# A change to a kernel

A Trainium2 kernel in raw Bass. Each change is traced through the code before it is run; then its result is given, and at the end why.

## The inputs

The reference program's inputs, by name, type and shape:

~~~text
L0_attn_hidden_states: float32 [4, 512, 512]
L0_attn_q_weight: float32 [512, 512]
L0_attn_q_scale: float32 [512]
L0_attn_k_weight: float32 [128, 512]
L0_attn_k_scale: float32 [128]
L0_attn_v_weight: float32 [128, 512]
L0_attn_v_scale: float32 [128]
L0_attn_o_weight: float32 [512, 512]
L0_attn_o_scale: float32 [512]
L0_ffn_w1: float32 [1792, 512]
L0_ffn_mean_w1: float32 [1792, 512]
L0_ffn_w2: float32 [512, 1792]
L0_ffn_mean_w2: float32 [512, 1792]
L0_ffn_w3: float32 [1792, 512]
L0_ffn_mean_w3: float32 [1792, 512]
~~~

## The kernel

This version passes the check below. Parts that the changes do not touch are left out, as marked.

~~~python
import numpy as np
import concourse.bass as bass
from concourse import mybir
from contextlib import ExitStack
FP32 = mybir.dt.float32
FP32R = mybir.dt.float32r
BF16 = mybir.dt.bfloat16
I32 = mybir.dt.int32
ALU = mybir.AluOpType
ACT = mybir.ActivationFunctionType
AX = mybir.AxisListType
P = 128
BATCH, SEQ, HID = 4, 512, 512
HEADS, KV_HEADS = 32, 8
HEAD_DIM = HID // HEADS
REP = HEADS // KV_HEADS
GROUPS = BATCH * KV_HEADS
INTER = 1792
KT = HID // P
TT = SEQ // P
NT = BATCH * TT
IT = INTER // P
QT, KTILE, VTILE, OT = 0, 4, 5, 6
WTILES = 10
# ... lines 25 to 27 left out
GUARD = 1e6
# ... lines 29 to 31 left out
def positive(eng, sem, value):
    if not isinstance(value, int) or value > 0:
        eng.wait_ge(sem, value)
def settle(eng):
    eng.nop(nofuse=True)
class Chain:
    def __init__(self, eng, sem):
        self.eng, self.sem, self.base, self.k, self.saved = eng, sem, 0, 0, 0
    def link(self, ins):
        ins.then_inc(self.sem, 1)
        self.k += 1
        self.eng.wait_ge(self.sem, self.base + self.k)
    def enter(self, i, per):
        self.saved, self.per = self.base + self.k, per
        self.base, self.k = self.saved + i * per, 0
    def leave(self, times):
        assert self.k == self.per, (self.k, self.per)
        self.base, self.k = self.saved + times * self.per, 0
def decoder_layer(nc, x, q_w, q_s, k_w, k_s, v_w, v_s, o_w, o_s, w1, m1, w2, m2, w3, m3, out):
    ctx = ExitStack()
    def sem(name):
        return ctx.enter_context(nc.semaphore(name))
    def sems(name, n):
        return [sem(f"{name}{i}") for i in range(n)]
    def region(scope):
        return lambda name, shape, dt=FP32: scope.enter_context(nc.sbuf_tensor(name, shape, dt))
    q_dram = nc.dram_tensor("q_parts", [GROUPS, 2, HEAD_DIM, REP, SEQ], FP32, kind="Internal").ap()
    k_dram = nc.dram_tensor("k_stack", [GROUPS, 4 * HEAD_DIM, SEQ], FP32, kind="Internal").ap()
    fac_dram = nc.dram_tensor("factors", [2, WTILES, P], FP32, kind="Internal").ap()
    att_dram = nc.dram_tensor("attended", [GROUPS // 4, TT, P, 4 * 64], FP32, kind="Internal").ap()
    x1_dram = nc.dram_tensor("residual", [NT, P, HID], FP32, kind="Internal").ap()
    keep = region(ctx)
    ident = keep("ident", [P, P])
# ... lines 65 to 79 stand in the diff
        scl = sb("scl", [P, WTILES])
        wstat = sb("wstat", [P, 6, WTILES])
        stats = sb("stats", [P, NT, 6])
# ... lines 83 to 89 stand in the diff
        q_hi = sb("q_hi", [P, 5, SEQ], FP32R)
# ... lines 91 to 98 stand in the diff
        k_slot = [sb(f"k_slot{s}", [STACK, SEQ], FP32R) for s in range(4)]
        v_slot = [sb(f"v_slot{s}", [P, TT, 32]) for s in range(2)]
        probs = [sb(f"probs{s}", [P, REP, SEQ]) for s in range(2)]
        nmx = [sb(f"nmx{s}", [P, REP * TT]) for s in range(2)]
        shift = [sb(f"shift{s}", [REP * TT, 2, P], FP32R) for s in range(2)]
# ... lines 104 to 129 stand in the diff
        mn = [sb(f"mn{p}", [P, 3, HID]) for p in range(2)]
        sg = [sb(f"sg{p}", [P, 3, HID]) for p in range(2)]
        dsum = sb("dsum", [P, 3, IT])
        dtot = sb("dtot", [P, 3])
# ... lines 134 to 149 stand in the diff
    w_in = sems("w_in", 3)
    scl_in = sem("scl_in")
# ... lines 152 to 157 left out
    fac_in = sem("fac_in")
# ... lines 159 to 161 left out
    xn_ok = sems("xn_ok", 2)
    xT_ok = sems("xT_ok", 2)
    xh_ok = sems("xh_ok", 2)
    xl_ok = sems("xl_ok", 2)
# ... lines 166 to 169 left out
    ql_ok = sem("ql_ok")
    part_out = sems("part_out", 5)
# ... lines 172 to 179 stand in the diff
    vs_ok = sem("vs_ok")
    s_mm = sem("s_mm")
# ... lines 182 to 185 left out
    shift_in = sems("shift_in", 4)
# ... lines 187 to 190 left out
    uT_ok = sem("uT_ok")
    rec_ok = sem("rec_ok")
# ... lines 193 to 198 stand in the diff
    o_mm = sem("o_mm")
# ... lines 200 to 236 stand in the diff
    @block.sync
    def _(sp):
        for b in range(BATCH):
            sp.dma_start(x_sb[:, b * TT:(b + 1) * TT, :],
                         x[b].rearrange("(t p) c -> p t c", p=P)).then_inc(x_in[b], 16)
        sp.wait_ge(wstat_ok, 3)
# ... lines 243 to 251 stand in the diff
                for m in range(5):
                    for part, (src, ready) in enumerate(((q_hi, qh_ok), (q_lo, ql_ok))):
                        sp.wait_ge(ready, 5 * b + m + 1)
                        if m < 4:
                            for half_tile in range(2):
                                g = 8 * b + 2 * m + half_tile
                                dst = q_dram[bass.ds(g, 1), part].rearrange("o d j t -> (o j) d t")
                                rows = src[64 * half_tile:64 * half_tile + 64, m, :].bitcast(FP32)
                                sp.dma_start(dst, rows).then_inc(part_out[m], 16)
                        else:
                            for copy in range(2):
                                r = (2 * part + copy) * HEAD_DIM
                                dst = k_dram[bass.ds(8 * b, 8), r:r + HEAD_DIM, :]
                                sp.dma_start(dst, src[:, m, :].bitcast(FP32)).then_inc(part_out[m], 16)
        for m in range(5):
            sp.wait_ge(part_out[m], BATCH * 64)
        sp.wait_ge(v_ok, BATCH)
        sp.wait_ge(slot_init, 14)
        def load_group(g, s):
# ... lines 271 to 274 left out
            sp.dma_start(k_slot[s][0:SHIFT_ROW].bitcast(FP32),
                         k_dram[bass.ds(g, 1)].rearrange("o r t -> (o r) t")).then_inc(slot_in[s], 16)
        def load_shift(g, s):
            for part, ready in enumerate((sh_hi, sh_lo)):
                sp.wait_ge(ready, g + 1)
                sp.dma_start(q_slot[s][SHIFT_ROW + part:SHIFT_ROW + part + 1].bitcast(FP32).rearrange("o j (t c) -> o (j t) c", c=P),
                             shift[s % 2][:, part, :].bitcast(FP32)).then_inc(shift_in[s], 16)
        def store_att(i, s):
            sp.wait_ge(att_ok, 4 * i + s + 1)
# ... lines 284 to 288 left out
        def sp_steps(i, first=False, last=False):
            for s in range(4):
                g = 4 * i + s
                if not (last and s > 0):
                    positive(sp, t_mm, 16 * g)
# ... lines 294 to 296 left out
                if not (first and s == 0):
                    store_att(*((i, s - 1) if s else (i - 1, 3)))
        sp_steps(0, first=True)
        with sp.Fori(1, GROUPS // 4 - 1) as i:
            sp_steps(i)
        sp_steps(GROUPS // 4 - 1, last=True)
# ... lines 303 to 317 stand in the diff
                    e = 2 * i + p
                    sp.wait_ge(tile_done[p], 3 * (lap * (IT // 2) + i))
                    for k, (w, m) in enumerate(((w1, m1), (w3, m3))):
                        sp.dma_start(wn[p][:, k, :], w[bass.ds(e * P, P), :]).then_inc(wn_in[p], 16)
                        sp.dma_start(mn[p][:, k, :], m[bass.ds(e * P, P), :]).then_inc(wn_in[p], 16)
                    for w, dst in ((w2, wn), (m2, mn)):
# ... lines 324 to 338 stand in the diff
        pool.wait_ge(const_ok, 1)
        nc.gpsimd.affine_select(out=ident[:], in_=ident[:], compare_op=ALU.not_equal, fill=1.0, base=0,
                                pattern=[[-1, P]], channel_multiplier=1).then_inc(const_ok, 1)
        pool.wait_ge(const_ok, 2)
        nc.gpsimd.tensor_copy(ident16[:], ident[:]).then_inc(const_ok, 1)
# ... lines 344 to 346 left out
        pool.wait_ge(stat_ch, 2 * NT + 1)
# ... lines 348 to 356 left out
        pool.wait_ge(v_ok, BATCH)
        for m in range(5):
            pool.wait_ge(part_out[m], BATCH * 64)
# ... lines 360 to 364 left out
        def fill_values(g, s):
            settle(pool)
            nc.gpsimd.tensor_copy(v_slot[s][:, :, 0:HEAD_DIM],
                                  v_sb[:, bass.ds(g, 1), :, :].rearrange("p o t d -> p (o t) d")).then_inc(vs_ok, 1)
# ... lines 369 to 371 left out
        def pool_steps(base, first=False, last=False):
# ... lines 373 to 383 left out
                        fill_values(g + 1, (s + 1) % 2)
        pool_steps(0, first=True)
# ... lines 386 to 412 stand in the diff
        for src, t0, tiles in ((q_s, QT, 4), (k_s, KTILE, 1), (v_s, VTILE, 1), (o_s, OT, 4)):
            act.dma_start(scl[:, t0:t0 + tiles], src.rearrange("(t p) -> p t", p=P),
                          allow_slow_non_contiguous=True).then_inc(scl_in, 16)
        act.wait_ge(wstat_ok, 1)
        for m in range(WTILES):
# ... lines 418 to 420 left out
        with act.Fori(0, 2) as i:
            for p in range(2):
                b = 2 * i + p
                for kt in range(KT):
# ... lines 425 to 427 left out
                    nc.scalar.activation(xh[p][:, kt, :], BANK[kt], ACT.Copy).then_inc(xh_ok[p], 1)
# ... lines 429 to 436 left out
        act.wait_ge(v_ok, BATCH)
        def act_steps(base, first=False, last=False):
# ... lines 439 to 449 left out
        def copy_u(g):
            act.wait_ge(pv_mm, 4 * g + 4)
            positive(act, uT_ok, g)
            nc.scalar.activation(u_sb[:], BANK[6], ACT.Copy).then_inc(u_ok, 1)
        act_steps(0, first=True)
        with act.Fori(1, GROUPS // 4 - 1) as i:
            act_steps(4 * i)
        act_steps(GROUPS - 4, last=True)
# ... lines 458 to 472 stand in the diff
                act.wait_ge(wT_mm[p], 3 * i)
                nc.scalar.activation(sg[p][:], wn[p][:], ACT.Sign).then_inc(sg_ok[p], 1)
            for p in range(2):
                for k, dst in enumerate((w1T, w3T, w2T)):
# ... lines 477 to 502 stand in the diff
            dve.wait_ge(w_in[n], (16, 32, 16)[n])
            chain.link(v.tensor_reduce(wstat[:, 0, t0:t0 + tiles], w_nat[:, t0:t0 + tiles, :], AX.X, ALU.add,
                                       apply_absolute_value=True))
        chain.link(v.tensor_scalar(wstat[:, 1, :], wstat[:, 0, :], 1.0 / HID, 1e-8, ALU.mult, ALU.max))
        v.reciprocal(wstat[:, 2, :], wstat[:, 1, :]).then_inc(wstat_ok, 1)
        dve.wait_ge(scl_in, 64)
        chain.link(v.tensor_tensor(wstat[:, 5, :], wstat[:, 1, :], scl[:], ALU.mult))
        v.tensor_scalar(wstat[:, 3, :], wstat[:, 5, :], -FLT_MAX, FLT_MAX, ALU.max, ALU.min).then_inc(wstat_ok, 1)
        chain.link(v.tensor_scalar(wstat[:, 0, :], wstat[:, 5, :], 0.0, 0.0, ALU.mult, ALU.is_equal))
        v.tensor_scalar(wstat[:, 4, :], wstat[:, 0, :], -1.0, 1.0, ALU.mult, ALU.add).then_inc(wstat_ok, 1)
        for t in range(NT):
            dve.wait_ge(x_in[t // TT], 16)
            v.bn_stats(stats[:, t, :], x_sb[:, t, :]).then_inc(stat_ch, 1)
        for t in range(NT):
            dve.wait_ge(stat_ch, NT)
            v.bn_aggr(mv[:, t, :], stats[:, t, :]).then_inc(stat_ch, 1)
        dve.wait_ge(stat_ch, 2 * NT)
        v.tensor_scalar(ve[:], mv[:, :, 1], EPS, None, ALU.add).then_inc(stat_ch, 1)
        for m in range(WTILES):
            dve.wait_ge(sgnT_ok, m + 1)
            dst = signs[:, :, m * P:(m + 1) * P] if m < OT else signs_o[:, :, (m - OT) * P:(m - OT + 1) * P]
# ... lines 524 to 530 stand in the diff
                dve.wait_ge(xT_ok[p], 4 * i)
                v.tensor_scalar(xn[p][:, t, :], x_sb[:, bass.ds(tile, 1), :].rearrange("p o c -> p (o c)"),
# ... lines 533 to 539 stand in the diff
                for kt in range(KT):
                    dve.wait_ge(xh_ok[p], 4 * i + kt + 1)
                    v.tensor_tensor(xl[p][:, kt, :], BANK[kt], xh[p][:, kt, :].bitcast(FP32),
                                    ALU.subtract).then_inc(xl_ok[p], 1)
            for p in range(2):
                b = 2 * i + p
                for m in range(5):
# ... lines 547 to 551 left out
                    v.tensor_scalar(g_alt[:], y, GUARD, -GUARD, ALU.min, ALU.max)
                    chain.link(v.tensor_scalar(g_mask[:], y, wstat[:, 4, m:m + 1], 0.0, ALU.mult, ALU.is_equal))
                    settle(dve)
# ... lines 555 to 572 stand in the diff
                last.then_inc(v_ok, 1)
            chain.leave(2)
        for m in range(5):
            dve.wait_ge(part_out[m], BATCH * 64)
# ... lines 577 to 589 left out
        def split_shift(g, s, reused):
# ... lines 591 to 593 left out
            src = BANK[7][0:REP * TT, 0:P]
            v.tensor_scalar(shift[s % 2][:, 0, :], src, -SHIFT_MAX, SHIFT_MAX, ALU.max, ALU.min).then_inc(sh_hi, 1)
            dve.wait_ge(sh_hi, g + 1)
            v.scalar_tensor_tensor(shift[s % 2][:, 1, :], src, -SHIFT_MAX, shift[s % 2][:, 0, :].bitcast(FP32),
                                   ALU.max, ALU.subtract).then_inc(sh_lo, 1)
        def normalise(g, s, reused):
# ... lines 600 to 605 left out
            v.tensor_tensor(att[s % 2][:].rearrange("p t (j d) -> p (t j) d", d=HEAD_DIM), u[:, :, 0:HEAD_DIM],
                            u_rec[:].unsqueeze(2).to_broadcast([P, REP * TT, HEAD_DIM]), ALU.mult
                            ).then_inc(att_ok, 1)
        def dve_steps(i, first=False, last=False):
# ... lines 610 to 628 left out
        dve_steps(0, first=True)
        with dve.Fori(1, GROUPS // 4 - 1) as i:
            dve_steps(i)
        dve_steps(GROUPS // 4 - 1, last=True)
# ... lines 633 to 673 stand in the diff
                v.tensor_reduce(dsum[:, :, bass.ds(2 * i + p, 1)], wn[p][:], AX.X, ALU.add,
                                apply_absolute_value=True).then_inc(tile_done[p], 3)
        for p in range(2):
            dve.wait_ge(tile_done[p], 3 * (IT // 2))
        v.tensor_reduce(dtot[:], dsum[:], AX.X, ALU.add).then_inc(dtot_ok, 1)
        dve.wait_ge(ctot_mm, 1)
        v.tensor_scalar(coeff[:], BANK[7][:, 0:3], 1.0 / (INTER * HID), None, ALU.mult).then_inc(coeff_ok, 1)
        dve.wait_ge(coeff_ok, 1)
        with dve.Fori(0, IT // 2) as i:
            for p in range(2):
                dve.wait_ge(sg_ok[p], i + 1)
# ... lines 685 to 718 stand in the diff
            pe.wait_ge(sgn_ok, m + 1)
            positive(pe, signs_ok, m - 3)
            for kt in range(KT):
                last = tr(BANK[m % 4].bitcast(BF16)[:, kt * P:(kt + 1) * P], w_sgn[:, m, kt * P:(kt + 1) * P], ident16[:])
            last.then_inc(sgnT_ok, 1)
        pe.wait_ge(signs_ok, WTILES)
        with pe.Fori(0, 2) as i:
# ... lines 726 to 732 left out
            for p in range(2):
# ... lines 734 to 742 left out
                pe.wait_ge(vy_ok, b)
# ... lines 744 to 750 left out
        pe.wait_ge(v_ok, BATCH)
# ... lines 752 to 763 left out
        def transpose_maxima(g, s, before):
            pe.wait_ge(s_max, 8 * g + 8)
            positive(pe, att_ok, before)
            tr(BANK[7][0:REP * TT, 0:P], nmx[s % 2][:], ident[:]).then_inc(mT_ok, 1)
# ... lines 768 to 789 left out
        def pe_steps(i, first=False, last=False):
            for s in range(4):
                g = 4 * i + s
                for kt in range(TT):
# ... lines 794 to 804 left out
                    if kt == 2 and last and s == 3:
                        pe.wait_ge(att_ok, g - 1)
# ... lines 807 to 812 left out
        pe_steps(0, first=True)
        with pe.Fori(1, GROUPS // 4 - 1) as i:
            pe_steps(i)
        pe_steps(GROUPS // 4 - 1, last=True)
# ... lines 817 to 846 stand in the diff
                for k in range(3):
                    pe.wait_ge(tile_done[p], 3 * (IT // 2) + 3 * i + k + 1)
                    for t in range(TT):
                        last = tr(BANK[3 * p + k][:, t * P:(t + 1) * P], sg[p][:, k, t * P:(t + 1) * P], ident[:])
                    last.then_inc(wT_mm[p], 1)
        for p in range(2):
            pe.wait_ge(wT_ok[p], 3 * (IT // 2))
        pe.wait_ge(coeff_ok, 1)
        def three(o, lhs_hi, lhs_lo, rhs_hi, rhs_lo, first, final):
# ... lines 856 to 890 stand in the diff
        "L0_ffn_w1", "L0_ffn_mean_w1", "L0_ffn_w2", "L0_ffn_mean_w2", "L0_ffn_w3", "L0_ffn_mean_w3"]
_OUTS = [((BATCH, SEQ, HID), "float32")]
# ... lines 893 to 909 left out
~~~

## The check

Each version is built for the chip and then run in the instruction-level simulator with its race detector on. The run must end, and the outputs must be finite and agree with the reference within bounds. A version can fail by a data race, a semaphore race, a deadlock, NaN or inf, wrong values, a read of memory that it has not written, or a refusal by the build. The simulator fills memory that was never written with NaN and refuses most reads of bytes that still belong to an earlier tile. The race detector takes semaphore waits and drains, with what follows from them, as order. Queue order serves between TensorE's matmuls and transposes, except in the row-tile case below; on another engine it does not order a compute instruction's write after an earlier compute instruction's read, whatever the distance. It also counts as data races, when nothing orders them, two engines on one PSUM bank and 32-partition quadrant, reads included; two matmuls from different row tiles of one tiling mode into one bank and quadrant; and two Pool instructions in which different Q7 cores both read or both write the same 16 partitions, the cores being counted from each operand's start partition. A wait on an engine's compute instruction covers its earlier compute instructions. Most reads of SBUF or PSUM bytes last written under another tensor's name are refused, padding included.

## Change 1, to the kernel above

~~~diff
--- before.py
+++ after.py
@@ -65,15 +65,14 @@
     ident16 = keep("ident16", [P, P], BF16)
     half = keep("minus_half", [P, NT])
     ones = keep("ones", [P, P])
-    x2T = keep("x2T", [P, NT, SEQ])
+    signs_o = keep("signs_o", [P, KT, HID], FP32R)
+    fac_row = keep("fac_row", [P, 2, WTILES - VTILE, P])
     until_c = ExitStack()
     mid = region(until_c)
-    signs_o = mid("signs_o", [P, KT, HID], FP32R)
-    fac_row = mid("fac_row", [P, 2, WTILES, P])
-    x_sb = mid("x_sb", [P, NT, HID])
     v_sb = mid("v_sb", [P, GROUPS, TT, HEAD_DIM])
     with ExitStack() as scope:
         sb = region(scope)
+        x_sb = sb("x_sb", [P, NT, HID])
         w_nat = sb("w_nat", [P, WTILES, HID])
         w_sgn = sb("w_sgn", [P, WTILES, HID], BF16)
         signs = sb("signs_qkv", [P, KT, BIT_IN], FP32R)
@@ -83,7 +82,7 @@
         mv = sb("mv", [P, NT, 2])
         ve = sb("ve", [P, NT])
         rstd = sb("rstd", [P, NT])
-        xn = [x2T[:, TT * p:TT * p + TT, :] for p in range(2)]
+        xn = [sb(f"xn{p}", [P, TT, HID]) for p in range(2)]
         xh = [sb(f"xh{p}", [P, KT, SEQ], FP32R) for p in range(2)]
         xl = [sb(f"xl{p}", [P, KT, SEQ], FP32R) for p in range(2)]
         yq = [w_nat[:, 5 * p:5 * p + 5, :] for p in range(2)]
@@ -91,8 +90,7 @@
         q_lo = sb("q_lo", [P, 5, SEQ], FP32R)
         g_mask = sb("g_mask", [P, SEQ], I32)
         g_alt = sb("g_alt", [P, SEQ])
-        vy = x2T[:, 2 * TT, :].rearrange("p (t c) -> p t c", c=P)
-        vz = sb("vz", [P, TT, P])
+        vy = sb("vy", [P, TT, P])
     with ExitStack() as scope:
         sb = region(scope)
         q_slot = [sb(f"q_slot{s}", [STACK, REP, SEQ], FP32R) for s in range(4)]
@@ -104,26 +102,24 @@
         u_sb = sb("u_sb", [P, SEQ])
         u_rec = sb("u_rec", [P, REP * TT])
         att = [sb(f"att{s}", [P, TT, 64]) for s in range(2)]
-    with ExitStack() as scope:
-        sb = region(scope)
-        an = [sb(f"an{p}", [P, TT, HID]) for p in range(1)]
-        ah = [sb(f"ah{p}", [P, KT, SEQ], FP32R) for p in range(1)]
-        al = [sb(f"al{p}", [P, KT, SEQ], FP32R) for p in range(1)]
-        oy = [sb(f"oy{p}", [P, SEQ]) for p in range(1)]
-        o_mask = sb("o_mask", [P, SEQ], I32)
-        o_alt = sb("o_alt", [P, SEQ])
-        oz = sb("oz", [P, SEQ])
-        x1 = sb("x1", [P, TT, HID])
-        st2 = sb("st2", [P, TT, 6])
-        mv2 = sb("mv2", [P, TT, 2])
-        ve2 = sb("ve2", [P, TT])
-        rstd2 = sb("rstd2", [P, TT])
-        xn2 = sb("xn2", [P, TT, HID])
     until_c.close()
     late = region(ctx)
     w1T = late("w1T", [P, IT, HID])
     w3T = late("w3T", [P, IT, HID])
     w2T = late("w2T", [P, IT, HID])
+    fxh = late("fxh", [P, KT, SEQ], FP32R)
+    fxl = late("fxl", [P, KT, SEQ], FP32R)
+    an = late("an", [P, TT, HID])
+    ah = late("ah", [P, KT, SEQ], FP32R)
+    al = late("al", [P, KT, SEQ], FP32R)
+    x1 = late("x1", [P, TT, HID])
+    oy = late("oy", [P, SEQ])
+    o_mask = late("o_mask", [P, SEQ], I32)
+    o_alt = late("o_alt", [P, SEQ])
+    st2 = late("st2", [P, TT, 6])
+    mv2 = late("mv2", [P, TT, 2])
+    ve2 = late("ve2", [P, TT])
+    rstd2 = late("rstd2", [P, TT])
     with ExitStack() as scope:
         sb = region(scope)
         wn = [sb(f"wn{p}", [P, 3, HID]) for p in range(2)]
@@ -134,16 +130,14 @@
         coeff = sb("coeff", [P, 3])
     with ExitStack() as scope:
         sb = region(scope)
-        wh = [sb(f"wh{p}", [P, 3, HID], FP32R) for p in range(2)]
-        wl = [sb(f"wl{p}", [P, 3, HID], FP32R) for p in range(2)]
-        fxh = sb("fxh", [P, KT, SEQ], FP32R)
-        fxl = sb("fxl", [P, KT, SEQ], FP32R)
-        gate = [sb(f"gate{p}", [P, SEQ]) for p in range(2)]
-        hid = [sb(f"hid{p}", [P, SEQ]) for p in range(2)]
+        wh = [sb(f"wh{p}", [P, 2, HID], FP32R) for p in range(2)]
+        wl = [sb(f"wl{p}", [P, 2, HID], FP32R) for p in range(2)]
+        dh = [sb(f"dh{p}", [P, HID], FP32R) for p in range(2)]
+        dl = [sb(f"dl{p}", [P, HID], FP32R) for p in range(2)]
+        gate = sb("gate", [P, SEQ])
         hh = [sb(f"hh{p}", [P, SEQ], FP32R) for p in range(2)]
         hl = [sb(f"hl{p}", [P, SEQ], FP32R) for p in range(2)]
-        x1r = sb("x1r", [P, TT, HID])
-        ob = [sb(f"ob{p}", [P, HID]) for p in range(2)]
+        res = [sb(f"res{p}", [P, HID]) for p in range(2)]
     psum = ctx.enter_context(nc.psum_tensor("psum", [P, 8, 512], FP32))
     BANK = [psum[:, i, :] for i in range(8)]
     x_in = sems("x_in", BATCH)
@@ -172,8 +166,6 @@
     v_mm = sems("v_mm", 2)
     vy_ok = sem("vy_ok")
     v_ok = sem("v_ok")
-    def w_source(m):
-        return {0: q_w, 1: q_w, 2: q_w, 3: q_w, 4: k_w, 5: v_w}.get(m, o_w)
     slot_in = sems("slot_in", 4)
     cleared = sem("cleared")
     slot_init = sem("slot_init")
@@ -193,6 +185,7 @@
     att_ok = sem("att_ok")
     att_out = sems("att_out", 2)
     an_in = sem("an_in")
+    x_again = sem("x_again")
     aT_ok = sem("aT_ok")
     ah_ok = sem("ah_ok")
     al_ok = sem("al_ok")
@@ -200,37 +193,41 @@
     oy_ok = sem("oy_ok")
     x1_ok = sem("x1_ok")
     x1_out = sem("x1_out")
+    c_ch = sem("c_ch")
     ve2_ok = sem("ve2_ok")
     rstd2_ok = sem("rstd2_ok")
     xn2_ok = sem("xn2_ok")
     x2T_mm = sem("x2T_mm")
-    x2T_ok = sem("x2T_ok")
-    c_ch = sem("c_ch")
+    fxh_ok = sem("fxh_ok")
+    fxl_ok = sem("fxl_ok")
     wn_in = sems("wn_in", 2)
     d_ok = sems("d_ok", 2)
+    tile_done = sems("tile_done", 2)
     dtot_ok = sem("dtot_ok")
     ctot_mm = sem("ctot_mm")
     coeff_ok = sem("coeff_ok")
     sg_ok = sems("sg_ok", 2)
-    tile_done = sems("tile_done", 2)
     wT_mm = sems("wT_mm", 2)
     wT_ok = sems("wT_ok", 2)
-    fxh_ok = sem("fxh_ok")
-    fxl_ok = sem("fxl_ok")
-    wh_a = sems("wh_a", 2)
-    wh_p = sems("wh_p", 2)
-    wl_ok = sems("wl_ok", 2)
-    g_mm = sems("g_mm", 2)
-    u_mm = sems("u_mm", 2)
-    silu_ok = sems("silu_ok", 2)
-    h_ok = sems("h_ok", 2)
-    hh_ok = sems("hh_ok", 2)
-    hl_ok = sems("hl_ok", 2)
-    d_mm = sems("d_mm", 2)
-    x1r_in = sem("x1r_in")
-    ob_ok = sem("ob_ok")
+    wh_ok = sem("wh_ok")
+    wl_ok = sem("wl_ok")
+    dh_ok = sem("dh_ok")
+    dl_ok = sem("dl_ok")
+    g_mm = sem("g_mm")
+    u_mm = sem("u_mm")
+    silu_ok = sem("silu_ok")
+    h_ok = sem("h_ok")
+    hh_ok = sem("hh_ok")
+    hl_ok = sem("hl_ok")
+    d_mm = sem("d_mm")
+    res_in = sems("res_in", 2)
+    res_ok = sem("res_ok")
     out_done = sems("out_done", 2)
     LAST_G = GROUPS - 1
+    GATE, UP, DOWN = 0, 1, 2
+    NORM_BANK = (6, 7, GATE, UP)
+    NORM_STEP = KT + TT
+    CREDIT = 2
     S_AHEAD = 14
     S_USES = GROUPS * 8
     block = ctx.enter_context(nc.Block())
@@ -243,9 +240,10 @@
         sp.dma_start(fac_dram.rearrange("a w p -> p a w"), wstat[:, 3:5, :],
                      allow_slow_non_contiguous=True).then_inc(fac_out, 16)
         sp.wait_ge(fac_out, 16)
-        sp.dma_start(fac_row[:].rearrange("p a w c -> p (a w c)"),
-                     fac_dram.rearrange("a w p -> (a w p)").unsqueeze(0).to_broadcast([P, 2 * WTILES * P])
-                     ).then_inc(fac_in, 16)
+        for a in range(2):
+            sp.dma_start(fac_row[:, a].rearrange("p w c -> p (w c)"),
+                         fac_dram[a, VTILE:].rearrange("w p -> (w p)").unsqueeze(0).to_broadcast([P, (WTILES - VTILE) * P])
+                         ).then_inc(fac_in, 16)
         with sp.Fori(0, 2) as i:
             for p in range(2):
                 b = 2 * i + p
@@ -303,15 +301,18 @@
         store_att(GROUPS // 4 - 1, 3)
         for s in range(2):
             sp.wait_ge(att_out[s], 16 * GROUPS // 2)
-        with sp.Fori(0, BATCH) as b:
-            sp.wait_ge(aT_ok, 4 * b)
+        def load_batch(b):
+            settle(sp)
             for part in range(2):
-                sp.dma_start(an[0][:, :, 256 * part:256 * part + 256],
+                sp.dma_start(an[:, :, 256 * part:256 * part + 256],
                              att_dram[bass.ds(2 * b + part, 1)].rearrange("o t p c -> (o p) t c")).then_inc(an_in, 16)
+            sp.dma_start(x1[:], x[bass.ds(b, 1)].rearrange("o (t p) c -> (o p) t c", p=P)).then_inc(x_again, 16)
+        def store_residual(b):
             sp.wait_ge(x1_ok, 4 * (b + 1))
+            settle(sp)
             sp.dma_start(x1_dram[bass.ds(4 * b, 4)].rearrange("t p c -> p t c"), x1[:]).then_inc(x1_out, 16)
-        sp.wait_ge(x2T_ok, NT)
-        sp.wait_ge(x1_out, 16 * BATCH)
+        load_batch(0)
+        store_residual(0)
         with sp.Fori(0, 2) as lap:
             with sp.Fori(0, IT // 2) as i:
                 for p in range(2):
@@ -324,15 +325,36 @@
                         sp.dma_start(dst[p][:, 2, :].rearrange("p (t c) -> p t c", c=P),
                                      w[:, bass.ds(e * P, P)].rearrange("(t p) c -> p t c", p=P)
                                      ).then_inc(wn_in[p], 16)
-        with sp.Fori(0, BATCH) as b:
-            sp.wait_ge(ob_ok, 4 * b)
-            sp.dma_start(x1r[:], x1_dram[bass.ds(4 * b, 4)].rearrange("t p c -> p t c")).then_inc(x1r_in, 16)
+        def finish_batch(b):
+            def load_res(t):
+                settle(sp)
+                sp.dma_start(res[t % 2][:], x1_dram[bass.ds(4 * b + t, 1)].rearrange("o p c -> (o p) c")
+                             ).then_inc(res_in[t % 2], 16)
+            sp.wait_ge(x1_out, 16 * (b + 1))
+            load_res(0)
+            load_res(1)
             for t in range(TT):
-                sp.wait_ge(ob_ok, 4 * b + t + 1)
+                sp.wait_ge(res_ok, 4 * b + t + 1)
+                settle(sp)
                 sp.dma_start(out[bass.ds(b, 1), t * P:(t + 1) * P, :].rearrange("o p c -> (o p) c"),
-                             ob[t % 2][:]).then_inc(out_done[t % 2], 16)
+                             res[t % 2][:]).then_inc(out_done[t % 2], 16)
+                if t < 2:
+                    sp.wait_ge(out_done[t % 2], 32 * b + 16)
+                    load_res(t + 2)
         for p in range(2):
-            sp.wait_ge(out_done[p], 16 * NT // 2)
+            sp.wait_ge(wT_mm[p], 3 * (IT // 2))
+        with sp.Fori(0, BATCH - 1) as b:
+            sp.wait_ge(x2T_mm, 4 * (b + 1))
+            sp.wait_ge(x1_out, 16 * (b + 1))
+            sp.wait_ge(xn2_ok, 4 * (b + 1))
+            load_batch(b + 1)
+            store_residual(b + 1)
+            finish_batch(b)
+            for p in range(2):
+                sp.wait_ge(out_done[p], 32 * (b + 1))
+        finish_batch(BATCH - 1)
+        for p in range(2):
+            sp.wait_ge(out_done[p], 32 * BATCH)
     @block.gpsimd
     def _(pool):
         nc.gpsimd.memset(ident[:], 0.0).then_inc(const_ok, 1)
@@ -386,27 +408,36 @@
         with pool.Fori(1, GROUPS // 4 - 1) as i:
             pool_steps(4 * i)
         pool_steps(GROUPS - 4, last=True)
-        with pool.Fori(0, BATCH) as b:
+        def norm_factor(b):
             pool.wait_ge(ve2_ok, b + 1)
             nc.gpsimd.tensor_tensor(rstd2[:], ve2[:], half[:, 0:TT], ALU.pow).then_inc(rstd2_ok, 1)
+        norm_factor(0)
         with pool.Fori(0, 2) as lap:
             with pool.Fori(0, IT // 2) as i:
                 for p in range(2):
                     use = lap * (IT // 2) + i
                     pool.wait_ge(wn_in[p], 96 * (use + 1))
                     nc.gpsimd.tensor_tensor(wn[p][:], wn[p][:], mn[p][:], ALU.subtract).then_inc(d_ok[p], 1)
-        with pool.Fori(0, BATCH) as b:
-            with pool.Fori(0, IT // 2) as i:
-                for p in range(2):
-                    use = (IT // 2) * b + i
-                    pool.wait_ge(d_mm[p], use)
-                    pool.wait_ge(wT_ok[0], 3 * (IT // 2))
-                    pool.wait_ge(wT_ok[1], 3 * (IT // 2))
-                    settle(pool)
-                    nc.gpsimd.tensor_copy(wh[p][:, 2, :], w2T[:, bass.ds(2 * i + p, 1), :].rearrange("p o c -> p (o c)")
-                                          ).then_inc(wh_p[p], 1)
+        def split_down(b, e, src, parity):
+            n = IT * b + e
+            pool.wait_ge(d_mm, CREDIT + n - 1)
+            settle(pool)
+            nc.gpsimd.tensor_copy(dh[parity][:], w2T[:, bass.ds(src, 1), :].rearrange("p o c -> p (o c)")
+                                  ).then_inc(dh_ok, 1)
+        for p in range(2):
+            pool.wait_ge(wT_ok[p], 3 * (IT // 2))
+        with pool.Fori(0, BATCH - 1) as b:
+            for e in range(NORM_STEP + 1):
+                split_down(b, e, e, e % 2)
+            norm_factor(b + 1)
+            for e in range(NORM_STEP + 1, IT):
+                split_down(b, e, e, e % 2)
+        with pool.Fori(0, IT // 2) as i:
+            for p in range(2):
+                split_down(BATCH - 1, 2 * i + p, 2 * i + p, p)
     @block.scalar
     def _(act):
+        act.nop(nofuse=True).then_inc(silu_ok, CREDIT)
         for n, (src, t0, tiles) in enumerate(((q_w, QT, 4), (k_w, KTILE, 1), (v_w, VTILE, 1), (o_w, OT, 4))):
             act.dma_start(w_nat[:, t0:t0 + tiles, :], src.rearrange("(t p) c -> p t c", p=P)
                           ).then_inc(w_in[(0, 1, 1, 2)[n]], 16)
@@ -458,15 +489,18 @@
         copy_u(LAST_G)
         act.wait_ge(att_out[0], 16 * GROUPS // 2)
         act.wait_ge(att_out[1], 16 * GROUPS // 2)
-        with act.Fori(0, BATCH) as b:
-            for kt in range(KT):
-                act.wait_ge(aT_ok, 4 * b + kt + 1)
-                act.wait_ge(o_mm, 4 * b)
-                nc.scalar.activation(ah[0][:, kt, :], BANK[kt], ACT.Copy).then_inc(ah_ok, 1)
-            for kt in range(KT):
-                act.wait_ge(x2T_mm, 4 * b + kt + 1)
-                nc.scalar.activation(x2T[:, bass.ds(4 * b + kt, 1), :].rearrange("p o c -> p (o c)"), BANK[kt],
-                                     ACT.Copy).then_inc(x2T_ok, 1)
+        def hi_attended(b, kt):
+            act.wait_ge(aT_ok, 4 * b + kt + 1)
+            positive(act, o_mm, 4 * b)
+            nc.scalar.activation(ah[:, kt, :], BANK[6 + kt % 2], ACT.Copy).then_inc(ah_ok, 1)
+        def hi_norm(b, kt):
+            act.wait_ge(x2T_mm, 4 * b + kt + 1)
+            positive(act, u_mm, IT * b)
+            nc.scalar.activation(fxh[:, kt, :], BANK[NORM_BANK[kt]], ACT.Copy).then_inc(fxh_ok, 1)
+        for kt in range(KT):
+            hi_attended(0, kt)
+        for kt in range(KT):
+            hi_norm(0, kt)
         with act.Fori(0, IT // 2) as i:
             for p in range(2):
                 act.wait_ge(d_ok[p], IT // 2 + i + 1)
@@ -477,26 +511,43 @@
                     act.wait_ge(wT_mm[p], 3 * i + k + 1)
                     nc.scalar.activation(dst[:, bass.ds(2 * i + p, 1), :].rearrange("p o c -> p (o c)"),
                                          BANK[3 * p + k], ACT.Copy).then_inc(wT_ok[p], 1)
-        with act.Fori(0, BATCH) as b:
+        def hi_gate_up(n, src, parity):
+            if n is not None:
+                act.wait_ge(u_mm, n - 1)
+            for k, w in enumerate((w1T, w3T)):
+                nc.scalar.activation(wh[parity][:, k, :], w[:, bass.ds(src, 1), :].rearrange("p o c -> p (o c)"),
+                                     ACT.Copy).then_inc(wh_ok, 1)
+        def act_tile(b, e, nxt, p):
+            n = IT * b + e
+            act.wait_ge(g_mm, n + 1)
+            act.wait_ge(hl_ok, CREDIT + n)
+            nc.scalar.activation(gate[:], BANK[GATE], ACT.Silu).then_inc(silu_ok, 1)
+            act.wait_ge(h_ok, CREDIT + n + 1)
+            act.wait_ge(d_mm, CREDIT + n - 1)
+            nc.scalar.activation(hh[p][:], gate[:], ACT.Copy).then_inc(hh_ok, 1)
+            if nxt is not None:
+                hi_gate_up(n + 2, nxt, p)
+        for p in range(2):
+            act.wait_ge(wT_ok[p], 3 * (IT // 2))
+        for p in range(2):
+            hi_gate_up(None, p, p)
+        with act.Fori(0, BATCH - 1) as b:
+            for e in range(IT):
+                act_tile(b, e, (e + 2) % IT, e % 2)
+                if e < KT:
+                    hi_attended(b + 1, e)
             for kt in range(KT):
-                act.wait_ge(u_mm[0], (IT // 2) * b)
-                act.wait_ge(u_mm[1], (IT // 2) * b)
-                nc.scalar.activation(fxh[:, kt, :], x2T[:, bass.ds(4 * b + kt, 1), :].rearrange("p o c -> p (o c)"),
-                                     ACT.Copy).then_inc(fxh_ok, 1)
-            with act.Fori(0, IT // 2) as i:
-                for p in range(2):
-                    use = (IT // 2) * b + i
-                    act.wait_ge(d_mm[p], use)
-                    for k, src in enumerate((w1T, w3T)):
-                        nc.scalar.activation(wh[p][:, k, :], src[:, bass.ds(2 * i + p, 1), :].rearrange("p o c -> p (o c)"),
-                                             ACT.Copy).then_inc(wh_a[p], 1)
-                    act.wait_ge(g_mm[p], use + 1)
-                    act.wait_ge(h_ok[p], use)
-                    nc.scalar.activation(gate[p][:], BANK[p], ACT.Silu).then_inc(silu_ok[p], 1)
-                    act.wait_ge(h_ok[p], use + 1)
-                    nc.scalar.activation(hh[p][:], hid[p][:], ACT.Copy).then_inc(hh_ok[p], 1)
+                hi_norm(b + 1, kt)
+        with act.Fori(0, IT // 2 - 1) as i:
+            for p in range(2):
+                act_tile(BATCH - 1, 2 * i + p, 2 * i + p + 2, p)
+        for e in range(IT - 2, IT):
+            act_tile(BATCH - 1, e, None, e % 2)
     @block.vector
     def _(dve):
+        dve.nop(nofuse=True).then_inc(h_ok, CREDIT)
+        dve.nop(nofuse=True).then_inc(hl_ok, CREDIT)
+        dve.nop(nofuse=True).then_inc(res_ok, CREDIT)
         v = nc.vector
         chain = Chain(dve, dve_ch)
         for n, (t0, tiles) in enumerate(((QT, 4), (KTILE, 2), (OT, 4))):
@@ -524,7 +575,7 @@
             src = BANK[m % 4].bitcast(BF16)[:, 0:HID].rearrange("p (t c) -> p t c", c=P)
             v.tensor_copy(dst, src).then_inc(signs_ok, 1)
         dve.wait_ge(rstd_ok, 1)
-        dve.wait_ge(fac_in, 16)
+        dve.wait_ge(fac_in, 32)
         def norm(i, p):
             for t in range(TT):
                 tile = 4 * (2 * i + p) + t
@@ -533,7 +584,7 @@
                                 mv[:, bass.ds(tile, 1), 0:1].rearrange("p o c -> p (o c)"),
                                 rstd[:, bass.ds(tile, 1)], ALU.subtract, ALU.mult).then_inc(xn_ok[p], 1)
         with dve.Fori(0, 2) as i:
-            chain.enter(i, 2 * (5 + 3))
+            chain.enter(i, 2 * (5 + 2))
             for p in range(2):
                 norm(i, p)
             for p in range(2):
@@ -555,18 +606,17 @@
                     v.copy_predicated(g_alt[:], g_mask[:], y).then_inc(yg_ok, 1)
                     dve.wait_ge(qh_ok, 5 * b + m + 1)
                     v.tensor_tensor(q_lo[:, m, :], g_alt[:], q_hi[:, m, :].bitcast(FP32), ALU.subtract).then_inc(ql_ok, 1)
-                row = [fac_row[:, a, VTILE, :].unsqueeze(1).to_broadcast([P, TT, P]) for a in range(2)]
+                row = [fac_row[:, a, 0, :].unsqueeze(1).to_broadcast([P, TT, P]) for a in range(2)]
                 alt = g_alt[:].rearrange("p (t c) -> p t c", c=P)
                 mask = g_mask[:].rearrange("p (t c) -> p t c", c=P)
                 dve.wait_ge(v_mm[p], i + 1)
-                v.tensor_tensor(vy, BANK[7].rearrange("p (t c) -> p t c", c=P), row[0], ALU.mult).then_inc(vy_ok, 1)
+                v.tensor_tensor(vy[:], BANK[7].rearrange("p (t c) -> p t c", c=P), row[0], ALU.mult).then_inc(vy_ok, 1)
                 dve.wait_ge(vy_ok, b + 1)
                 dve.wait_ge(ql_ok, 5 * (b + 1))
-                v.tensor_scalar(alt, vy, GUARD, -GUARD, ALU.min, ALU.max)
-                chain.link(v.tensor_tensor(vz[:], vy, row[1], ALU.mult))
-                chain.link(v.tensor_scalar(mask, vz[:], 0.0, None, ALU.is_equal))
+                v.tensor_scalar(alt, vy[:], GUARD, -GUARD, ALU.min, ALU.max)
+                chain.link(v.scalar_tensor_tensor(mask, vy[:], 0.0, row[1], ALU.mult, ALU.is_equal))
                 settle(dve)
-                chain.link(v.copy_predicated(alt, mask, vy))
+                chain.link(v.copy_predicated(alt, mask, vy[:]))
                 for kv in range(KV_HEADS):
                     last = v.tensor_copy(v_sb[:, bass.ds(8 * b + kv, 1), :, :].rearrange("p o t d -> p (o t) d"),
                                          alt[:, :, kv * HEAD_DIM:(kv + 1) * HEAD_DIM])
@@ -633,41 +683,50 @@
         normalise(LAST_G, 3, 16 * (GROUPS // 2 - 1))
         for p in range(2):
             dve.wait_ge(att_out[p], 16 * GROUPS // 2)
-        with dve.Fori(0, BATCH) as b:
-            chain.enter(b, TT * 7 + 1)
-            for kt in range(KT):
-                dve.wait_ge(ah_ok, 4 * b + kt + 1)
-                v.tensor_tensor(al[0][:, kt, :], BANK[kt], ah[0][:, kt, :].bitcast(FP32), ALU.subtract
-                                ).then_inc(al_ok, 1)
-            row = [fac_row[:, a, OT:OT + 4, :].rearrange("p t c -> p (t c)") for a in range(2)]
-            for t in range(TT):
-                y = oy[0][:]
-                dve.wait_ge(o_mm, 4 * b + t + 1)
-                v.tensor_tensor(y, BANK[4 + t % 2], row[0], ALU.mult).then_inc(oy_ok, 1)
-                dve.wait_ge(oy_ok, 4 * b + t + 1)
-                chain.link(v.tensor_tensor(o_alt[:], y, y, ALU.is_equal))
-                chain.link(v.scalar_tensor_tensor(o_alt[:], o_alt[:], GUARD, y, ALU.mult, ALU.min))
-                chain.link(v.tensor_scalar(o_alt[:], o_alt[:], -GUARD, None, ALU.max))
-                chain.link(v.tensor_tensor(oz[:], y, row[1], ALU.mult))
-                chain.link(v.tensor_scalar(o_mask[:], oz[:], 0.0, None, ALU.is_equal))
-                settle(dve)
-                chain.link(v.copy_predicated(o_alt[:], o_mask[:], y))
-                dve.wait_ge(x1_out, 16 * b)
-                v.tensor_tensor(x1[:, t, :], x_sb[:, bass.ds(4 * b + t, 1), :].rearrange("p o c -> p (o c)"),
-                                o_alt[:], ALU.add).then_inc(x1_ok, 1)
-                dve.wait_ge(x1_ok, 4 * b + t + 1)
-                chain.link(v.bn_stats(st2[:, t, :], x1[:, t, :]))
+        def lo_attended(b, kt):
+            dve.wait_ge(ah_ok, 4 * b + kt + 1)
+            v.tensor_tensor(al[:, kt, :], BANK[6 + kt % 2], ah[:, kt, :].bitcast(FP32), ALU.subtract).then_inc(al_ok, 1)
+        def lo_norm(b, kt):
+            dve.wait_ge(fxh_ok, 4 * b + kt + 1)
+            v.tensor_tensor(fxl[:, kt, :], BANK[NORM_BANK[kt]], fxh[:, kt, :].bitcast(FP32), ALU.subtract
+                            ).then_inc(fxl_ok, 1)
+        def residual(b, t, chain):
+            row = [fac_row[:, a, OT - VTILE:OT - VTILE + KT, :].rearrange("p t c -> p (t c)") for a in range(2)]
+            y = oy[:]
+            dve.wait_ge(o_mm, 4 * b + t + 1)
+            v.tensor_tensor(y, BANK[6 + t % 2], row[0], ALU.mult).then_inc(oy_ok, 1)
+            dve.wait_ge(oy_ok, 4 * b + t + 1)
+            chain.link(v.tensor_tensor(o_alt[:], y, y, ALU.is_equal))
+            chain.link(v.scalar_tensor_tensor(o_alt[:], o_alt[:], GUARD, y, ALU.mult, ALU.min))
+            v.tensor_scalar(o_alt[:], o_alt[:], -GUARD, None, ALU.max)
+            chain.link(v.scalar_tensor_tensor(o_mask[:], y, 0.0, row[1], ALU.mult, ALU.is_equal))
+            settle(dve)
+            chain.link(v.copy_predicated(o_alt[:], o_mask[:], y))
+            if t == 0:
+                dve.wait_ge(x_again, 16 * (b + 1))
+            v.tensor_tensor(x1[:, t, :], x1[:, t, :], o_alt[:], ALU.add).then_inc(x1_ok, 1)
+            dve.wait_ge(x1_ok, 4 * b + t + 1)
+            chain.link(v.bn_stats(st2[:, t, :], x1[:, t, :]))
+        def second_norm(b, chain):
             settle(dve)
             for t in range(TT):
                 last = v.bn_aggr(mv2[:, t, :], st2[:, t, :])
             chain.link(last)
             v.tensor_scalar(ve2[:], mv2[:, :, 1], EPS, None, ALU.add).then_inc(ve2_ok, 1)
             dve.wait_ge(rstd2_ok, b + 1)
-            dve.wait_ge(x2T_mm, 4 * b)
+            dve.wait_ge(aT_ok, 4 * (b + 1))
             for t in range(TT):
-                v.tensor_scalar(xn2[:, t, :], x1[:, t, :], mv2[:, t, 0:1], rstd2[:, t:t + 1],
+                v.tensor_scalar(an[:, t, :], x1[:, t, :], mv2[:, t, 0:1], rstd2[:, t:t + 1],
                                 ALU.subtract, ALU.mult).then_inc(xn2_ok, 1)
-            chain.leave(BATCH)
+        per_batch = TT * 5 + 1
+        c_chain = Chain(dve, c_ch)
+        for kt in range(KT):
+            lo_attended(0, kt)
+        for t in range(TT):
+            residual(0, t, c_chain)
+        second_norm(0, c_chain)
+        for kt in range(KT):
+            lo_norm(0, kt)
         with dve.Fori(0, IT // 2) as i:
             for p in range(2):
                 dve.wait_ge(d_ok[p], i + 1)
@@ -685,34 +744,53 @@
                 for k in range(3):
                     v.scalar_tensor_tensor(sg[p][:, k, :], sg[p][:, k, :], coeff[:, k:k + 1], mn[p][:, k, :],
                                            ALU.mult, ALU.add).then_inc(tile_done[p], 1)
-        with dve.Fori(0, BATCH) as b:
+        def lo_gate_up(done, src, parity):
+            for k, w in enumerate((w1T, w3T)):
+                dve.wait_ge(wh_ok, done + k + 1)
+                v.tensor_tensor(wl[parity][:, k, :], w[:, bass.ds(src, 1), :].rearrange("p o c -> p (o c)"),
+                                wh[parity][:, k, :].bitcast(FP32), ALU.subtract).then_inc(wl_ok, 1)
+        def dve_tile(b, e, src, nxt, p):
+            n = IT * b + e
+            dve.wait_ge(silu_ok, CREDIT + n + 1)
+            dve.wait_ge(u_mm, n + 1)
+            v.tensor_tensor(gate[:], gate[:], BANK[UP], ALU.mult).then_inc(h_ok, 1)
+            dve.wait_ge(hh_ok, n + 1)
+            v.tensor_tensor(hl[p][:], gate[:], hh[p][:].bitcast(FP32), ALU.subtract).then_inc(hl_ok, 1)
+            dve.wait_ge(dh_ok, n + 1)
+            v.tensor_tensor(dl[p][:], w2T[:, bass.ds(src, 1), :].rearrange("p o c -> p (o c)"),
+                            dh[p][:].bitcast(FP32), ALU.subtract).then_inc(dl_ok, 1)
+            if nxt is not None:
+                lo_gate_up(2 * (n + 2), nxt, p)
+        def results(b):
+            dve.wait_ge(d_mm, CREDIT + IT * (b + 1))
+            for t in range(TT):
+                dve.wait_ge(res_in[t % 2], 32 * b + 16 * (t // 2 + 1))
+                v.tensor_tensor(res[t % 2][:], BANK[DOWN + t], res[t % 2][:], ALU.add).then_inc(res_ok, 1)
+        for p in range(2):
+            lo_gate_up(2 * p, p, p)
+        with dve.Fori(0, BATCH - 1) as b:
+            c_chain.enter(b, per_batch)
+            for e in range(IT):
+                dve_tile(b, e, e, (e + 2) % IT, e % 2)
+                if e < KT:
+                    lo_attended(b + 1, e)
+                elif e < KT + TT:
+                    residual(b + 1, e - KT, c_chain)
+                elif e == NORM_STEP:
+                    second_norm(b + 1, c_chain)
             for kt in range(KT):
-                dve.wait_ge(fxh_ok, 4 * b + kt + 1)
-                v.tensor_tensor(fxl[:, kt, :], x2T[:, bass.ds(4 * b + kt, 1), :].rearrange("p o c -> p (o c)"),
-                                fxh[:, kt, :].bitcast(FP32), ALU.subtract).then_inc(fxl_ok, 1)
-            with dve.Fori(0, IT // 2) as i:
-                for p in range(2):
-                    use = (IT // 2) * b + i
-                    for k, src in enumerate((w1T, w3T, w2T)):
-                        if k < 2:
-                            dve.wait_ge(wh_a[p], 2 * use + k + 1)
-                        else:
-                            dve.wait_ge(wh_p[p], use + 1)
-                        v.tensor_tensor(wl[p][:, k, :], src[:, bass.ds(2 * i + p, 1), :].rearrange("p o c -> p (o c)"),
-                                        wh[p][:, k, :].bitcast(FP32), ALU.subtract).then_inc(wl_ok[p], 1)
-                    dve.wait_ge(silu_ok[p], use + 1)
-                    dve.wait_ge(u_mm[p], use + 1)
-                    dve.wait_ge(hh_ok[p], use)
-                    v.tensor_tensor(hid[p][:], gate[p][:], BANK[2 + p], ALU.mult).then_inc(h_ok[p], 1)
-                    dve.wait_ge(hh_ok[p], use + 1)
-                    v.tensor_tensor(hl[p][:], hid[p][:], hh[p][:].bitcast(FP32), ALU.subtract).then_inc(hl_ok[p], 1)
-            for t in range(TT):
-                dve.wait_ge(d_mm[1], (IT // 2) * (b + 1))
-                dve.wait_ge(x1r_in, 16 * (b + 1))
-                dve.wait_ge(out_done[t % 2], 16 * (2 * b + t // 2))
-                v.tensor_tensor(ob[t % 2][:], BANK[4 + t], x1r[:, t, :], ALU.add).then_inc(ob_ok, 1)
+                lo_norm(b + 1, kt)
+            results(b)
+            c_chain.leave(BATCH - 1)
+        with dve.Fori(0, IT // 2 - 1) as i:
+            for p in range(2):
+                dve_tile(BATCH - 1, 2 * i + p, 2 * i + p, 2 * i + p + 2, p)
+        for e in range(IT - 2, IT):
+            dve_tile(BATCH - 1, e, e, None, e % 2)
+        results(BATCH - 1)
     @block.tensor
     def _(pe):
+        pe.nop(nofuse=True).then_inc(d_mm, CREDIT)
         mm, tr = nc.tensor.matmul, nc.tensor.transpose
         pe.wait_ge(const_ok, 5)
         for m in range(WTILES):
@@ -817,30 +895,45 @@
         weigh_values(LAST_G, 3, TT - 1)
         pe.wait_ge(att_ok, LAST_G)
         transpose_values(LAST_G, GROUPS)
-        with pe.Fori(0, BATCH) as b:
-            pe.wait_ge(an_in, 32 * (b + 1))
-            pe.wait_ge(x2T_ok, 4 * b)
-            pe.wait_ge(att_ok, GROUPS)
+        def transpose_attended(b, kt):
+            if kt == 0:
+                pe.wait_ge(an_in, 32 * (b + 1))
+                positive(pe, fxl_ok, 4 * b)
+            if kt >= 2:
+                pe.wait_ge(al_ok, 4 * b + kt - 1)
+            for t in range(TT):
+                last = tr(BANK[6 + kt % 2][:, t * P:(t + 1) * P], an[:, t, kt * P:(kt + 1) * P], ident[:])
+            last.then_inc(aT_ok, 1)
+        def project(b, t):
+            if t == 0:
+                pe.wait_ge(al_ok, 4 * (b + 1))
+            if t >= 2:
+                pe.wait_ge(oy_ok, 4 * b + t - 1)
             for kt in range(KT):
-                for t in range(TT):
-                    last = tr(BANK[kt][:, t * P:(t + 1) * P], an[0][:, t, kt * P:(kt + 1) * P], ident[:])
-                last.then_inc(aT_ok, 1)
-            pe.wait_ge(al_ok, 4 * (b + 1))
+                mm(BANK[6 + t % 2], ah[:, kt, t * P:(t + 1) * P], signs_o[:, kt, :], start=(kt == 0), stop=False)
+                last = mm(BANK[6 + t % 2], al[:, kt, t * P:(t + 1) * P], signs_o[:, kt, :],
+                          start=False, stop=(kt == KT - 1))
+            last.then_inc(o_mm, 1)
+        def transpose_norm(b, kt):
+            if kt == 0:
+                pe.wait_ge(xn2_ok, 4 * (b + 1))
+                pe.wait_ge(oy_ok, 4 * (b + 1))
+            if kt >= 2:
+                if not isinstance(b, int):
+                    pe.wait_ge((silu_ok, h_ok)[kt - 2], CREDIT + IT * b)
             for t in range(TT):
-                pe.wait_ge(oy_ok, 4 * b + max(t - 1, 0))
-                for kt in range(KT):
-                    mm(BANK[4 + t % 2], ah[0][:, kt, t * P:(t + 1) * P], signs_o[:, kt, :], start=(kt == 0), stop=False)
-                    last = mm(BANK[4 + t % 2], al[0][:, kt, t * P:(t + 1) * P], signs_o[:, kt, :],
-                              start=False, stop=(kt == KT - 1))
-                last.then_inc(o_mm, 1)
-            pe.wait_ge(xn2_ok, 4 * (b + 1))
-            for kt in range(KT):
-                for t in range(TT):
-                    last = tr(BANK[kt][:, t * P:(t + 1) * P], xn2[:, t, kt * P:(kt + 1) * P], ident[:])
-                last.then_inc(x2T_mm, 1)
+                last = tr(BANK[NORM_BANK[kt]][:, t * P:(t + 1) * P], an[:, t, kt * P:(kt + 1) * P], ident[:])
+            last.then_inc(x2T_mm, 1)
+        pe.wait_ge(att_ok, GROUPS)
+        for kt in range(KT):
+            transpose_attended(0, kt)
+        for t in range(TT):
+            project(0, t)
+        for kt in range(KT):
+            transpose_norm(0, kt)
         pe.wait_ge(dtot_ok, 1)
         mm(BANK[7][:, 0:3], ones[:], dtot[:], start=True, stop=True).then_inc(ctot_mm, 1)
-        pe.wait_ge(x2T_ok, NT)
+        pe.wait_ge(fxl_ok, KT)
         with pe.Fori(0, IT // 2) as i:
             for p in range(2):
                 pe.wait_ge(wT_ok[p], 3 * i)
@@ -856,35 +949,51 @@
             mm(o, lhs_hi, rhs_hi, start=first, stop=False)
             mm(o, lhs_hi, rhs_lo, start=False, stop=False)
             return mm(o, lhs_lo, rhs_hi, start=False, stop=final)
-        def gate_up(p, use):
-            for k, (b0, ok, done) in enumerate(((0, silu_ok, g_mm), (2, h_ok, u_mm))):
-                pe.wait_ge(wl_ok[p], 3 * use + k + 1)
-                pe.wait_ge(ok[p], use)
+        def gate_up(n, p, start=None):
+            for k, (bank, used, done) in enumerate(((GATE, silu_ok, g_mm), (UP, h_ok, u_mm))):
+                pe.wait_ge(wl_ok, 2 * n + k + 1)
+                pe.wait_ge(used, CREDIT + n)
                 for kt in range(KT):
                     c = slice(kt * P, (kt + 1) * P)
-                    last = three(BANK[b0 + p], wh[p][:, k, c], wl[p][:, k, c], fxh[:, kt, :], fxl[:, kt, :],
+                    last = three(BANK[bank], wh[p][:, k, c], wl[p][:, k, c], fxh[:, kt, :], fxl[:, kt, :],
                                  kt == 0, kt == KT - 1)
-                last.then_inc(done[p], 1)
-        def down(p, use, first, final):
-            pe.wait_ge(wl_ok[p], 3 * use + 3)
-            pe.wait_ge(hl_ok[p], use + 1)
+                last.then_inc(done, 1)
+        def down(n, p, first, final):
+            pe.wait_ge(dl_ok, n + 1)
+            pe.wait_ge(hl_ok, CREDIT + n + 1)
             for t in range(TT):
                 c = slice(t * P, (t + 1) * P)
-                last = three(BANK[4 + t], hh[p][:, c], hl[p][:, c], wh[p][:, 2, :], wl[p][:, 2, :], first, final)
-            last.then_inc(d_mm[p], 1)
-        with pe.Fori(0, BATCH) as b:
+                last = three(BANK[DOWN + t], hh[p][:, c], hl[p][:, c], dh[p][:], dl[p][:], first, final)
+            last.then_inc(d_mm, 1)
+        with pe.Fori(0, BATCH - 1) as b:
             pe.wait_ge(fxl_ok, 4 * (b + 1))
-            gate_up(0, (IT // 2) * b)
-            gate_up(1, (IT // 2) * b)
-            pe.wait_ge(ob_ok, 4 * b)
-            down(0, (IT // 2) * b, True, False)
-            with pe.Fori(1, IT // 2) as i:
-                use = (IT // 2) * b + i
-                gate_up(0, use)
-                down(1, use - 1, False, False)
-                gate_up(1, use)
-                down(0, use, False, False)
-            down(1, (IT // 2) * (b + 1) - 1, False, True)
+            for e in range(IT):
+                gate_up(IT * b + e, e % 2)
+                if e == 1:
+                    pe.wait_ge(res_ok, CREDIT + 4 * b)
+                if e > 0:
+                    down(IT * b + e - 1, (e - 1) % 2, e == 1, False)
+                if e < KT:
+                    transpose_attended(b + 1, e)
+                elif e < KT + TT:
+                    project(b + 1, e - KT)
+                elif e == IT - 2:
+                    for kt in range(2):
+                        transpose_norm(b + 1, kt)
+            for kt in range(2, KT):
+                transpose_norm(b + 1, kt)
+            down(IT * (b + 1) - 1, 1, False, True)
+        n = IT * (BATCH - 1)
+        pe.wait_ge(fxl_ok, 4 * BATCH)
+        gate_up(n, 0)
+        gate_up(n + 1, 1)
+        pe.wait_ge(res_ok, CREDIT + 4 * (BATCH - 1))
+        down(n, 0, True, False)
+        with pe.Fori(1, IT // 2) as i:
+            for p in range(2):
+                gate_up(n + 2 * i + p, p)
+                down(n + 2 * i + p - 1, 1 - p, False, False)
+        down(IT * BATCH - 1, 1, False, True)
     ctx.close()
 _INS = ["L0_attn_hidden_states", "L0_attn_q_weight", "L0_attn_q_scale", "L0_attn_k_weight", "L0_attn_k_scale",
         "L0_attn_v_weight", "L0_attn_v_scale", "L0_attn_o_weight", "L0_attn_o_scale",
~~~

### Trace

1. The diff, in order.
   - SBUF: `x2T` goes. `signs_o` and a shorter `fac_row` (five tiles) move to `keep`. `x_sb`, `xn`, `vy` become scope buffers. `fxh`, `fxl`, `an`, `ah`, `al`, `x1`, `oy` and others become `late`. `dh`, `dl`, one `gate` and `res` replace `hid`, `x1r` and `ob`.
   - Semaphores: `x_again`, `wh_ok`, `dh_ok`, `dl_ok`, `res_in`, `res_ok` are new. `CREDIT = 2` is added at the start to `silu_ok`, `h_ok`, `hl_ok`, `res_ok`, `d_mm`.
   - Banks: GATE 0, UP 1, DOWN 2 to 5; attention projection and norm use 6 and 7, and norm also 0 and 1.
   - SP: two `fac_row` DMAs; `load_batch`, `store_residual`, `finish_batch`.
   - Pool, ACT, DVE, PE: batch b+1's projection and norm are woven into batch b's FFN tiles.

2. Space in the last scope, in bytes per partition. `keep`: 512+256+64+512+8192+5120 = 14656. `late`: 3×28672 + 6×8192 + 3×2048 + 160 = 141472. Scope: `wh` 8192, `wl` 8192, `dh` 4096, `dl` 4096, `gate` 2048, `hh` 4096, `hl` 4096, `res` 4096 = 38912. The total is 195040, well under about 208 KiB. The `wn`/`mn`/`sg` scope is smaller, 193320.

3. `fac_row`: `fac_dram[a, VTILE:]` has 5 tiles, matching `WTILES - VTILE`. V uses index 0, and O uses `OT - VTILE` = 1 to 4. Two DMAs give 32, and DVE waits `fac_in, 32`, the full sum, so sharing the semaphore is harmless.

4. Chain counts. Each first-phase p has 5 links in the m loop plus 2 for V, and `2 * (5 + 2)` agrees. `residual` has 5 links (is_equal, GUARD, o_mask, copy_predicated, bn_stats); four times that plus one gives 21 = `per_batch`. The unlinked `-GUARD` clamp is followed by the linked `o_mask` instruction, whose wait covers earlier DVE work before `copy_predicated`.

5. Is `gate` safe as one buffer? ACT tile n waits `hl_ok, CREDIT + n`, so tile n-1's `hl` is done. DVE waits `silu_ok, CREDIT + n + 1`, multiplies in place, and signals `h_ok`. ACT waits `h_ok, CREDIT + n + 1` before `hh`. For n=0 the values are 2, 3, 3; for n=1 they are 3, 4, 4. These agree with the credits.

6. Are `hh`, `hl`, `dh`, `dl` safe at two slots? ACT and Pool wait `d_mm, CREDIT + n - 1`. At n=2 that is 3, that is, `down(0)` complete. `hl` is behind `hh_ok, n + 1` and `dl` behind `dh_ok, n + 1`. `hh_ok` and `dh_ok` have no credit on either side. Ordered.

7. `wh`/`wl`: after tile n, ACT has waited `g_mm, n + 1`, and `hi_gate_up(n + 2, ...)` waits `u_mm, n + 1`. So both readers of that slot are done. DVE waits `wh_ok` at 2(n+2)+k+1; with four increments from the prologue, tile 2 begins at 5. PE waits `wl_ok, 2 * n + k + 1`. The counts agree.

8. Banks 6 and 7. `transpose_attended(b+1, 0)` waits `fxl_ok, 4 * (b+1)`, covering both norm readers of the preceding batch. From kt=2, `al_ok` releases the pair. `project` starts at `al_ok, 4 * (b+1)` in its own b and alternates on `oy_ok`. `transpose_norm` waits all `oy_ok`. The later `ctot_mm` on bank 7 is behind `dtot_ok`, which DVE raises after `lo_norm`; `coeff_ok` precedes the next use.

9. Banks 0 and 1. `transpose_norm(b+1, 2)` waits `silu_ok, CREDIT + IT * (b+1)`, all 14 SiLU reads of the batch, and kt=3 waits the same count of `h_ok`. The next `gate_up` follows `fxl_ok`. The weight transposes on banks 0 to 5 wait `fxl_ok, KT`. DOWN banks wait `res_ok, CREDIT + 4 * b` at e=1: for b=1 that is 6, exactly four results past the credit.

10. Could the weaving deadlock? At e=8 DVE finishes its tile before `second_norm` waits for `rstd2_ok`. Pool reaches `norm_factor(b+1)` after `split_down` 8, which needs `d_mm` 9 in batch 0, supplied by `down(6)`. PE issues that at e=7. At batch end PE does norm transposes 2 and 3, then `down(13)`. ACT's tile 13 needs only `down(11)`, and DVE drains `lo_norm` before `results(b)`. No cycle shows in the printed lines.

11. `an` and `x1` reuse. SP waits `x2T_mm, 4*(b+1)`, `x1_out, 16*(b+1)` and `xn2_ok, 4*(b+1)` before `load_batch(b+1)`. These cover PE reads of `an`, the store's read of `x1`, and DVE's norm reads. `xn2` written into `an` waits `aT_ok, 4 * (b + 1)`. Both buffers are protected.

12. `res`: DVE `results(b)` waits `res_in[t % 2], 32*b + 16*(t//2 + 1)` and adds in place, raising `res_ok`. The block began with `dve.nop(nofuse=True).then_inc(res_ok, CREDIT)`, so batch 0's result t brings `res_ok` to 2+t+1 = 3, 4, 5, 6. Which value does SP ask for? `sp.wait_ge(res_ok, 4 * b + t + 1)`: 1, 2, 3, 4, with no `CREDIT`. PE's wait on the same semaphore has it.

13. First trip of `finish_batch(0)`. SP issues `load_res(0)` and `load_res(1)`. It waits `res_ok` ≥ 1, already true from the nop's 2. `settle(sp)` is only a nop. The output DMA then reads `res[0]` while the load into `res[0]` may be in flight; SP nowhere waits on `res_in`. The Trainium skill, in "DMA: Bandwidth & Descriptors", states that placing two DMAs on one queue does not order them and that only the completion semaphore does. Does another line close it? The earlier waits `x1_out`, `x2T_mm`, `xn2_ok` concern other transfers. None does.

14. The same store also races DVE's in-place add on `res[0]`. For t=1, `res_ok` ≥ 2 is met by the credit as well. At t=2 the wait for 3 proves only result 0, not result 2 on the reloaded slot. In batch 1 the waits 5 and 6 are already met by batch 0's results 2 and 3. So the shortfall of two persists in every batch.

15. Side effects: the store would send residual data without the FFN sum, or bytes not yet loaded. Those are wrong values. Both come from the same missing order. In batch 0, `load_res` may be issued well before `down(13)` finishes, and the nop's 2 already meets the wait at t=0, which so gives no protection on any schedule.

16. Weighing: space, chain counts, banks and the other credited semaphores hold. The unordered pair, load DMA write of `res[0]` against output DMA read, exists on every schedule from batch 0, and the detector should name it a data race. Wrong values are the next possibility. The forecast is a data race.

Verdict before the run: it fails with a data race (chance of passing: 3 in 100).

### Result

The version failed with a data race.

~~~text
RaceCondition: Single-core race (core 0)
READ(res0) without proper synchronization with prior op WRITE(res0) that updates res_in0 to 16, but this READ only waited on res_in0 >= 0. Both are SDMA packets (numbered per (queue, engine) ring, over the whole run, in the order their producers registered them): prior is packets on HWDGE queue of SP (qSPDynamicHW) engines 0,1,2,3,4,5,6,7,8,9,10,11,12,13,14,15 (#455 on engine 0); current is packets on HWDGE queue of SP (qSPDynamicHW) engines 0,1,2,3,4,5,6,7,8,9,10,11,12,13,14,15 (#457 on engine 0): same ring (engine 0), but no packet from #455 up to (not including) #457 carries DMB, and a bit  [cut]
Prior Instruction I-674 :  SP DMACopy out=[dt.float32@res0_set:[[512, 128], [1, 512]], R64[SP_bcreg0_lo:SP_bcreg0_hi]] in=[dt.float32@residual_set:R[SP_tmp_672][[512, 128], [1, 512]], R64[SP_bcreg0_lo:SP_bcreg0_hi]] queue=qSPDynamicHW mode=Copy oob_is_err=True cce_op=AluOpType.bypass single_packet=False ant_dge_precooked=True  update:S[res_in0]+=16
Current Instruction I-689 :  SP DMACopy out=[dt.float32@out_0_dram_set:R[SP_tmp_687][[512, 128], [1, 512]], R64[SP_bcreg1_lo:SP_bcreg1_hi]] in=[dt.float32@res0_set:[[512, 128], [1, 512]], R64[SP_bcreg1_lo:SP_bcreg1_hi]] queue=qSPDynamicHW mode=Copy oob_is_err=True cce_op=AluOpType.bypass single_packet=False ant_dge_precooked=True  update:S[out_done0]+=16
~~~

## Trying a fix

Steps 12 and 13 already found this fault. The message's prior I-674 is `load_res(0)`, raising `res_in0` to 16; current I-689 is the store from `res0` to `out_0_dram`, with `res_in0` waited only to 0. The repair adds the missing `CREDIT` to SP's wait on `res_ok`.

~~~diff
--- before.py
+++ after.py
@@ -335,5 +335,5 @@
             load_res(1)
             for t in range(TT):
-                sp.wait_ge(res_ok, 4 * b + t + 1)
+                sp.wait_ge(res_ok, CREDIT + 4 * b + t + 1)
                 settle(sp)
                 sp.dma_start(out[bass.ds(b, 1), t * P:(t + 1) * P, :].rearrange("o p c -> (o p) c"),
~~~

Batch 0 now asks for 3, 4, 5, 6, each raised only by that result's add. That add waits on `res_in`, so the store follows both load and add, and each reload still follows `out_done`. SP blocks longer, but batch b+1's loads and residual store precede the wait, so no cycle appears. Space and other counts stay. The main risk is a second fault in the large change that the early stop hid. Chance of passing: 86 in 100.

The patched version passed the check.

The run confirms that adding `CREDIT` to this one wait cures the fault with no other line changed, and that the forecast's hidden second fault does not show in the simulator; the patched version was not run on a chip. It supplies the order the credit had taken away and adds no more, so no valid overlap and no part of the change is lost. PE's wait on `res_ok` already carried the credit, so no further place needs mending.

## Why change 1 failed

The deciding rule is on the Trainium skill's DMA page: a DMA that reads what an earlier DMA wrote can see stale data even on the same queue, and what orders the read is a wait for the earlier DMA's full completion count. Here DVE makes that wait, and `res_ok` has to pass it on to SP. The old kernel stored `ob` behind `ob_ok`, which carried no credit. A chip would be harmed: it could store stale bytes, or the residual without the FFN sum (not run there).

The trace in hindsight. The deciding steps were 12 and 13, and both hold.

One step is false, without effect. Step 2 says "193320" for the `wn`/`mn`/`sg` scope: 14656 + 141472 + 36864 + 168 + 12 + 12 = 193184. Its other sum, 195040, recounts correctly.

The second race, in step 14 with DVE's add, has the same cause and is absent from the patched version. The closures of steps 5 to 11 are not settled by the failure. The patched version keeps their waits and counts unchanged, so its pass supports them in the simulator.

To carry over. When a change gives a semaphore a starting credit, list every wait on it on every engine and check that each counts the credit, so that the credit alone cannot stand in for an increment that the wait needs, above all where that wait alone orders a DMA load before a DMA store of the same buffer.
